# A change to a kernel

A Trainium2 kernel in raw Bass. Each change is traced through the code before it is run; then its result is given, and at the end why.

## The reference

~~~python
import numpy as np
import jax
import jax.numpy as jnp
def _softmax(x, axis=-1):
    return jax.nn.softmax(x, axis=axis)
def _gelu(x):
    return jax.nn.gelu(x, approximate=True)
def _silu(x):
    return jax.nn.silu(x)
def _sigmoid(x):
    return jax.nn.sigmoid(x)
def _layernorm(x, axis=-1, eps=1e-05):
    m = jnp.mean(x, axis=axis, keepdims=True)
    v = jnp.var(x, axis=axis, keepdims=True)
    return (x - m) / jnp.sqrt(v + eps)
def _scatter_add(tgt, idx, src, axis=0):
    return tgt.at[idx].add(src)
def _segment_sum(src, seg, n):
    return jax.ops.segment_sum(src, seg, n)
kernel_name = 'mk_sandwich_d1_jaxref_r4_83e46d'
def setup_inputs(seed: int=0):
    np.random.seed(seed)
    _w = jnp.asarray
    def _L0_attn_setup():
        import jax, jax.numpy as jnp
        import numpy as np
        D_MODEL = 256
        NUM_HEADS = 16
        HEAD_DIM = D_MODEL // NUM_HEADS
        key = jax.random.key(seed)
        ks = jax.random.split(key, 5)
        B, S = (1, 1024)
        scale = 0.02
        return {'x': jax.random.normal(ks[0], (B, S, D_MODEL), dtype=jnp.float32), 'w_q': jax.random.normal(ks[1], (D_MODEL, D_MODEL), dtype=jnp.float32) * scale, 'w_k': jax.random.normal(ks[2], (D_MODEL, D_MODEL), dtype=jnp.float32) * scale, 'w_v': jax.random.normal(ks[3], (D_MODEL, D_MODEL), dtype=jnp.float32) * scale, 'w_o': jax.random.normal(ks[4], (D_MODEL, D_MODEL), dtype=jnp.float32) * scale}
    _L0_attn_in = _L0_attn_setup()
    def _L0_ffn_setup():
        import jax, jax.numpy as jnp
        import numpy as np
        DIM = 256
        def _reference_tuple_inner(x, W_r, W_k, W_v, mu_r, mu_k):
            B, T, C = x.shape
            x_prev = jnp.concatenate([jnp.zeros((B, 1, C), x.dtype), x[:, :-1, :]], axis=1)
            xr = mu_r * x + (1.0 - mu_r) * x_prev
            xk = mu_k * x + (1.0 - mu_k) * x_prev
            r = jax.nn.sigmoid(jnp.einsum('btc,dc->btd', xr, W_r))
            k = jnp.einsum('btc,dc->btd', xk, W_k)
            k_act = jnp.square(jax.nn.relu(k))
            out = r * jnp.einsum('btc,dc->btd', k_act, W_v)
            new_state = x[:, -1, :]
            return (out, new_state)
        key = jax.random.key(seed)
        ks = jax.random.split(key, 6)
        B, T, C = (8, 512, DIM)
        x = jax.random.normal(ks[0], (B, T, C), dtype=jnp.float32)
        s = 1.0 / np.sqrt(C)
        W_r = jax.random.uniform(ks[1], (C, C), jnp.float32, -s, s)
        W_k = jax.random.uniform(ks[2], (C, C), jnp.float32, -s, s)
        W_v = jax.random.uniform(ks[3], (C, C), jnp.float32, -s, s)
        mu_r = jax.random.uniform(ks[4], (C,), jnp.float32)
        mu_k = jax.random.uniform(ks[5], (C,), jnp.float32)
        return {'x': x, 'W_r': W_r, 'W_k': W_k, 'W_v': W_v, 'mu_r': mu_r, 'mu_k': mu_k}
    _L0_ffn_in = _L0_ffn_setup()
    _d = {'L0_attn_x': _L0_attn_in['x'], 'L0_attn_w_q': _L0_attn_in['w_q'], 'L0_attn_w_k': _L0_attn_in['w_k'], 'L0_attn_w_v': _L0_attn_in['w_v'], 'L0_attn_w_o': _L0_attn_in['w_o'], 'L0_ffn_W_r': _L0_ffn_in['W_r'], 'L0_ffn_W_k': _L0_ffn_in['W_k'], 'L0_ffn_W_v': _L0_ffn_in['W_v'], 'L0_ffn_mu_r': _L0_ffn_in['mu_r'], 'L0_ffn_mu_k': _L0_ffn_in['mu_k']}
    _x0 = _d['L0_attn_x']
    _d['L0_attn_x'] = jax.random.normal(jax.random.fold_in(jax.random.key(seed), 1), (8, 1024, 256), dtype=_x0.dtype)
    del _x0
    return _d
def reference(L0_attn_x, L0_attn_w_q, L0_attn_w_k, L0_attn_w_v, L0_attn_w_o, L0_ffn_W_r, L0_ffn_W_k, L0_ffn_W_v, L0_ffn_mu_r, L0_ffn_mu_k):
    def _L0_attn_ref(x, w_q, w_k, w_v, w_o):
        import jax, jax.numpy as jnp
        import numpy as np
        D_MODEL = 256
        NUM_HEADS = 16
        HEAD_DIM = D_MODEL // NUM_HEADS
        B, S, _ = x.shape
        q = x @ w_q.T
        k = x @ w_k.T
        v = x @ w_v.T
        q = q.reshape(B, S, NUM_HEADS, HEAD_DIM)
        k = k.reshape(B, S, NUM_HEADS, HEAD_DIM)
        v = v.reshape(B, S, NUM_HEADS, HEAD_DIM)
        scale = HEAD_DIM ** (-0.5)
        scores = jnp.einsum('bqhd,bkhd->bhqk', q, k) * scale
        weights = jax.nn.softmax(scores, axis=-1)
        out = jnp.einsum('bhqk,bkhd->bqhd', weights, v)
        concat = out.reshape(B, S, D_MODEL)
        return concat @ w_o.T
    def _L0_ffn_ref(x, W_r, W_k, W_v, mu_r, mu_k):
        import jax, jax.numpy as jnp
        import numpy as np
        DIM = 256
        def _reference_tuple_inner(x, W_r, W_k, W_v, mu_r, mu_k):
            B, T, C = x.shape
            x_prev = jnp.concatenate([jnp.zeros((B, 1, C), x.dtype), x[:, :-1, :]], axis=1)
            xr = mu_r * x + (1.0 - mu_r) * x_prev
            xk = mu_k * x + (1.0 - mu_k) * x_prev
            r = jax.nn.sigmoid(jnp.einsum('btc,dc->btd', xr, W_r))
            k = jnp.einsum('btc,dc->btd', xk, W_k)
            k_act = jnp.square(jax.nn.relu(k))
            out = r * jnp.einsum('btc,dc->btd', k_act, W_v)
            new_state = x[:, -1, :]
            return (out, new_state)
        return _reference_tuple_inner(x, W_r, W_k, W_v, mu_r, mu_k)[0]
    x = L0_attn_x
    x = x + _layernorm(_L0_attn_ref(_layernorm(x, axis=-1), L0_attn_w_q, L0_attn_w_k, L0_attn_w_v, L0_attn_w_o), axis=-1)
    x = x + _layernorm(_L0_ffn_ref(_layernorm(x, axis=-1), L0_ffn_W_r, L0_ffn_W_k, L0_ffn_W_v, L0_ffn_mu_r, L0_ffn_mu_k), axis=-1)
    return x
_drawn_inputs = setup_inputs
def setup_inputs(seed=0):
    import zlib
    import numpy as np
    out = dict(_drawn_inputs(seed))
    spreads = {}
    factors = {}
    for name, (base, spread) in spreads.items():
        noise = np.random.default_rng([zlib.crc32(name.encode()), seed]).standard_normal(out[name].shape)
        drawn = base * np.exp(spread * noise) if base else spread * noise
        out[name] = jnp.asarray(drawn.astype(out[name].dtype))
    for name, factor in factors.items():
        out[name] = (out[name] * factor).astype(out[name].dtype)
    return out
~~~

## The kernel

This version passes the check below.

~~~python
from contextlib import ExitStack
import collections
import itertools
import concourse.bass as bass
import numpy as np
from concourse import mybir
F32 = mybir.dt.float32
F32R = mybir.dt.float32r
BF16 = mybir.dt.bfloat16
I32 = mybir.dt.int32
ALU = mybir.AluOpType
ACT = mybir.ActivationFunctionType
AX = mybir.AxisListType
B, S, D, H = 8, 1024, 256, 16
EPS = 1e-5
SCALE = 0.25
RANGE = 40.0
TERMS = ((0, 0), (0, 1), (1, 0))
REST = "rest"
Q_RUNS = ((0, 0, 1), (1, 0, 2))
K_RUNS = ((0, 0, 2), (2, 0, 1))
ROWS, SHIFT = 50, 48
W_NAMES = ("wq", "wk", "wv", "wo", "wkf", "wvf", "wr")
class Engine:
    def __init__(self, sem):
        self.sem, self.n, self.queue = sem, 0, []
    def op(self, fn, *waits):
        self.n += 1
        self.queue.append((fn, waits, self.sem, 1))
        return (self.sem, self.n)
    def last(self):
        return (self.sem, self.n)
    def quiet(self, fn, *waits):
        self.queue.append((fn, waits, None, 0))
    def dma(self, fn, counter, *waits):
        counter[1] += 16
        self.queue.append((fn, waits, counter[0], 16))
        return (counter[0], counter[1])
def sandwich_kernel(nc, x, wpack, consts, out):
    with ExitStack() as ctx:
        def sb(name, shape, dt=F32):
            return ctx.enter_context(nc.sbuf_tensor(name, shape, dt))
        def sem(name):
            return ctx.enter_context(nc.semaphore(name))
        WH = sb("WH", [128, 7, 2, 256], F32R)
        WL = sb("WL", [128, 7, 2, 256], F32R)
        ident = sb("ident", [128, 128])
        mask = sb("mask", [128, 128])
        mu = sb("mu", [128, 4])
        ones = sb("ones", [128, 1])
        half = sb("half", [128, 8])
        xA = sb("xA", [128, 8, 256])
        xB = [sb(f"xB{i}", [128, 4, 256]) for i in range(2)]
        xnT = [sb(f"xnT{i}", [128, 2, 1024], F32R) for i in range(2)]
        A = sb("A", [128, 1024])
        Bf = [sb(f"B{i}", [128, 1024], F32R) for i in range(2)]
        C = [sb(f"C{i}", [128, 1024], F32R) for i in range(2)]
        Z = sb("Z", [128, 2, 516])
        CC = sb("CC", [128, 2, 16, 32])
        On = sb("On", [128, 512])
        T = [sb(f"T{i}", [128, 512]) for i in range(2)]
        cT = [sb(f"cT{i}", [128, 1024], F32R) for i in range(2)]
        parts = [[sb(f"p{i}{j}", [128, 512])[:, :] for j in range(2)] for i in range(2)]
        parts.append([CC[:, :, :, :].rearrange("p m y r -> p (m y r)")[:, j * 512:j * 512 + 512] for j in range(2)])
        parts.append([Z[:, :, :].rearrange("p a b -> p (a b)")[:, j * 512:j * 512 + 512] for j in range(2)])
        scratch = [sb(f"scratch{i}", [128, 512]) for i in range(3)]
        QS = [sb(f"QS{i}", [128, 2, 1024], F32R) for i in range(4)]
        KS = [sb(f"KS{i}", [128, 2, 1024], F32R) for i in range(4)]
        PT = [sb(f"PT{i}", [128, 4, 512]) for i in range(2)]
        V = [sb(f"V{i}", [128, 8, 16, 17]) for i in range(2)]
        st = sb("st", [128, 8, 6])
        mv = sb("mv", [128, 8, 2])
        ve = sb("ve", [128, 8])
        rs1 = sb("rs1", [128, 8])
        sth = sb("sth", [128, 4, 6])
        mvh = sb("mvh", [128, 4, 2])
        veh = sb("veh", [128, 4])
        rsh = sb("rsh", [128, 4])
        rec = sb("rec", [128, 16])
        gsm = sb("gsm", [128, 8])
        carry = sb("carry", [128, 2])
        flag = sb("flag", [1, 1], I32)
        mx = sb("mx", [128, 32])
        PS = [ctx.enter_context(nc.psum_tensor(f"S{i}", [128, 2, 512], F32)) for i in range(2)]
        PO = ctx.enter_context(nc.psum_tensor("O", [128, 512], F32))
        PM = [ctx.enter_context(nc.psum_tensor(f"M{i}", [128, 512], F32)) for i in range(3)]
        pe, act, dve, pool = (Engine(sem(f"s_{n}")) for n in ("pe", "act", "dve", "pool"))
        sp = Engine(None)
        s_const = [sem("s_const"), 0]
        s_w = [[sem(f"s_w{i}"), 0] for i in range(4)]
        s_xa = [[sem(f"s_xa{i}"), 0] for i in range(2)]
        s_xb = [[sem(f"s_xb{i}"), 0] for i in range(2)]
        s_out = [[sem(f"s_out{i}"), 0] for i in range(2)]
        s_qk = [[sem(f"s_qk{i}"), 0] for i in range(4)]
        s_first = [[sem(f"s_first{i}"), 0] for i in range(2)]
        s_scr = [[sem(f"s_scr{i}"), 0] for i in range(4)]
        scr = nc.dram_tensor("scr", [2, 16, 2, 16, 1024], F32, kind="Internal").ap()
        scr_half = [nc.dram_tensor(f"scr{n}", [2, 8, 2, 16, 512], F32, kind="Internal").ap() for n in range(2)]
        stored, scr_read = {}, {}
        g_pe, g_dve, g_sp = sem("g_pe"), sem("g_dve"), sem("g_sp")
        state = {"xA_read": None, "qk_read": None, "ln1": {}}
        x_here = {}
        def load_xa(b):
            for g in range(2):
                x_here[b, g] = sp.dma(lambda e, g=g: e.dma_start(
                    xA[:, 4 * g:4 * g + 4, :], x[b, g * 512:g * 512 + 512, :].rearrange("(t p) c -> p t c", p=128)),
                    s_xa[g], state["xA_read"])
        load_xa(0)
        sp.dma(lambda e: e.dma_start(ident[:, :], consts[:, 0:128]), s_const)
        sp.dma(lambda e: e.dma_start(mask[:, :], consts[:, 128:256]), s_const)
        c_here = sp.dma(lambda e: e.dma_start(mu[:, :], wpack[:, 3584:3588]), s_const)
        stage = {}
        xb_flat = [xB[i][:, :, :].rearrange("p t c -> p (t c)") for i in range(2)]
        for dst, names in ((A, ("wq", "wk")), (xb_flat[0], ("wv", "wo")), (xb_flat[1], ("wkf", "wvf")),
                           (T[0], ("wr",))):
            n = W_NAMES.index(names[0])
            tok = sp.dma(lambda e, dst=dst, n=n, k=len(names): e.dma_start(
                dst[:, 0:512 * k], wpack[:, 512 * n:512 * (n + k)]), s_w[n // 2])
            for k, name in enumerate(names):
                stage[name] = (dst[:, 512 * k:512 * k + 512], tok)
        pool.op(lambda e: e.memset(ones[:, :], 1.0))
        half_set = pool.op(lambda e: e.memset(half[:, :], -0.5))
        rows_set = {}
        def shift_rows(i):
            for a in range(2):
                rows = slice(64 * a + 32, 64 * a + 64)
                t = pool.op(lambda e, rows=rows: e.memset(KS[i][rows, :, :].bitcast(F32), 1.0), pool.last())
                rows_set[i] = pool.op(lambda e, rows=rows: e.memset(QS[i][rows, :, :].bitcast(F32), 0.0), t)
        for i in range(2):
            v_ones = dve.op(lambda e, i=i: e.memset(V[i][:, :, :, 16:17], 1.0))
        po_set = dve.op(lambda e: e.memset(PO[:, :], 1.0))
        bank_free = [[], [], []]
        waiting = []
        tile, took, now = [[], []], [0.0, 0.0], [None, None]
        step_now = [0]
        made = [0]
        resting = []
        class Block:
            def __init__(self, chain, half, ready, done, cost=2):
                self.chain, self.half, self.ready, self.done, self.cost = chain, half, ready, done, cost
                self.seen = None
        def until_rest(work):
            for said in work or ():
                if said == REST:
                    resting.append(work)
                    return
        def choose(age):
            behind = set()
            free = bank_free[made[0] % 3]
            for block in waiting if free is not None else ():
                if block.chain not in behind and block.seen is not None and step_now[0] >= block.seen + age:
                    waiting.remove(block)
                    block.bank = made[0] % 3
                    made[0] += 1
                    bank_free[block.bank] = None
                    return block, (*block.ready(), *free)
                behind.add(block.chain)
            return None, ()
        def begin(age):
            before = now[0]
            now[0], waits = choose(age)
            now[1] = before
            for a in range(2):
                took[a] = 0.0
                if now[a] is not None:
                    tile[a] = [(cost, fn, ()) for cost, fn in now[a].half(PM[now[a].bank], a)]
                    tile[a][0] = (*tile[a][0][:2], (now[a].token,) if a else waits)
            return bool(tile[0] or tile[1])
        def put():
            a = 0 if tile[0] and (took[0] <= took[1] or not tile[1]) else 1
            cost, fn, waits = tile[a].pop(0)
            took[a] += cost
            if tile[a]:
                pe.quiet(fn, *waits)
                return
            block = now[a]
            block.token = pe.op(fn, *waits)
            if a:
                until_rest(block.done(block.bank, PM[block.bank], block.token))
        def pump(left, age=1):
            for block in waiting:
                if block.seen is None and block.ready() is not None:
                    block.seen = step_now[0]
            while True:
                fresh = not (tile[0] or tile[1])
                if fresh and not begin(age):
                    return
                whole = max(sum(cost for cost, _, _ in tile[a]) for a in range(2))
                stop = max(took) + whole / 2 - .03 if fresh and whole > .5 else 1e9
                while (tile[0] or tile[1]) and max(took) < stop:
                    put()
                need = sum(block.cost for block in waiting) + bool(tile[0] or tile[1])
                if need < left:
                    return
                left = need + 1
        def run_all():
            while waiting or tile[0] or tile[1] or now[0] or resting:
                pump(0, 0)
                again, resting[:] = resting[:], []
                for work in again:
                    until_rest(work)
        def rows_of(a):
            return slice(64 * a, 64 * a + 64)
        def feature_half(name, mt, moving):
            n = W_NAMES.index(name)
            def half(m, a):
                rows, out = rows_of(a), []
                for k, (c, (i, j)) in enumerate(itertools.product(range(2), TERMS)):
                    w = (WH, WL)[i][rows, n, c, mt * 128:mt * 128 + 128]
                    out.append((.216, lambda e, k=k, w=w, v=moving(j, c, rows): e.matmul(
                        m[:, :], w, v, start=(a == 0 and k == 0), stop=(a == 1 and k == 5))))
                return out
            return half
        def token_half(name, still):
            n = W_NAMES.index(name)
            def half(m, a):
                rows, out = rows_of(a), []
                for k, (t, c, (i, j)) in enumerate(itertools.product(range(2), range(2), TERMS)):
                    w = (WH, WL)[j][rows, n, c, :]
                    out.append((.117, lambda e, k=k, t=t, w=w, v=still(i, c, t, rows): e.matmul(
                        m[:, t * 256:t * 256 + 256], v, w, start=(a == 0 and k == 0),
                        stop=(a == 1 and k % 6 == 5), skip_group_check=True)))
                return out
            return half
        def turn_half(src):
            def half(m, a):
                rows = rows_of(a)
                return [(.057, lambda e, t=t: e.transpose(m[:, t * 128 + 64 * a:t * 128 + 64 * a + 64],
                                                          src(t, rows), ident[rows, rows])) for t in range(4)]
            return half
        scratch_free = [[], [], []]
        lent = [0]
        def borrow():
            k = lent[0] % 3
            lent[0] += 1
            free, scratch_free[k] = scratch_free[k], None
            return k, scratch[k], free
        copier = ["act"]
        def side():
            return dve if copier[0] == "act" else pool
        def copy(dst, src, *waits):
            if copier[0] == "act":
                return act.op(lambda e: e.activation(dst, src, ACT.Copy), *waits)
            return dve.op(lambda e: e.tensor_copy(dst, src), *waits)
        v_ready = {}
        v_read = {}
        qk_ready, first_ready = {}, {}
        quad_done = {}
        part_read = [[], [], [], []]
        xnt_ready = {}
        ln1_r = {}
        def ln1_stats(b, g):
            ts = range(4 * g, 4 * g + 4)
            toks = [dve.op(lambda e, t=t: e.bn_stats(st[:, t, :], xA[:, t, :]), x_here[b, g]) for t in ts]
            for t, k in zip(ts, toks):
                d = dve.op(lambda e, t=t: e.bn_aggr(mv[:, t, :], st[:, t, :]), k)
            cols = slice(4 * g, 4 * g + 4)
            p = pool.op(lambda e, cols=cols: e.tensor_scalar(ve[:, cols], mv[:, cols, 1], EPS, None, ALU.add),
                        d, rows_set.get(3))
            ln1_r[g] = pool.op(lambda e, cols=cols: e.tensor_tensor(rs1[:, cols], ve[:, cols], half[:, cols],
                                                                    ALU.pow), p, half_set)
        def ln1_norm(b, g):
            for t in range(4 * g, 4 * g + 4):
                d = dve.op(lambda e, t=t: e.tensor_scalar(xA[:, t, :], xA[:, t, :], mv[:, t, 0:1],
                                                          rs1[:, t:t + 1], ALU.subtract, ALU.mult), ln1_r[g])
            state["ln1"][b, g] = d
        def p_turn(b, c, g):
            def ready():
                return (state["ln1"][b, g], c_here) if (b, g) in state["ln1"] else None
            def done(k, m, p):
                cols = slice(g * 512, g * 512 + 512)
                d = copy(xnT[0][:, c, cols], m[:, :], p, state["qk_read"])
                d = dve.op(lambda e: e.tensor_tensor(xnT[1][:, c, cols], m[:, :], xnT[0][:, c, cols].bitcast(F32),
                                                     ALU.subtract), d)
                bank_free[k] = [d]
                xnt_ready[b, c, g] = d
                state["xA_read"] = p
            return Block("ahead", turn_half(lambda t, rows: xA[rows, 4 * g + t, c * 128:c * 128 + 128]), ready, done, 1)
        def xnt_of(b, g, *more):
            def ready():
                found = [xnt_ready.get((b, c, g)) for c in range(2)]
                return None if None in found else (*found, *(split_of[name] for name in more))
            return ready
        def p_qk(b, i, mt, n):
            cols = slice(n * 512, n * 512 + 512)
            def done(k, m, p):
                state["qk_read"] = p
                u = i if (b, mt, n) != (0, 0, 1) else 2 + i
                hi, lo = parts[u]
                h = copy(hi.bitcast(F32R), m[:, :], p, *part_read[u])
                d = dve.op(lambda e: e.tensor_tensor(lo.bitcast(F32R), m[:, :], hi, ALU.subtract), h)
                bank_free[k] = [d]
                for j in range(2):
                    dst = scr_half[n][i, :, j, :, :] if (b, mt) == (0, 0) else scr[i, 8 * mt:8 * mt + 8, j, :, cols]
                    tok = sp.dma(lambda e, j=j, dst=dst: e.dma_start(dst, parts[u][j]), s_scr[u],
                                 (h, d)[j], *scr_read.get(mt, []))
                part_read[u] = [tok]
                stored.setdefault((b, mt), {})[u] = tok
            return Block("ahead", feature_half(("wq", "wk")[i], mt, lambda j, c, rows: xnT[j][rows, c, cols]),
                         xnt_of(b, n, "wk"), done)
        def p_v(b, g):
            def still(i, c, t, rows):
                return xnT[i][rows, c, (2 * g + t) * 128:(2 * g + t) * 128 + 128]
            def done(k, m, p):
                d = copy(
                    V[b % 2][:, 2 * g:2 * g + 2, :, 0:16],
                    m[:, :].rearrange("p (t h r) -> p t h r", t=2, h=16), p, v_read.get(b - 2), v_ones)
                bank_free[k] = [d]
                v_ready[b, g] = d
                state["qk_read"] = p
            return Block("ahead", token_half("wv", still), xnt_of(b, g // 2, "wv"), done)
        def spread(b, qd, half=None):
            waits = [*stored[b, qd // 2].values(), quad_done.get((b - 1, qd)), rows_set[qd]]
            src, cols = scr, slice(0, 1024)
            if half is not None:
                src, cols = scr_half[half], slice(512 * half, 512 * half + 512)
            for i, (dst, runs) in enumerate(((QS, Q_RUNS), (KS, K_RUNS))):
                for a, (slot, j, n) in itertools.product(range(2), runs):
                    tok = sp.dma(lambda e, i=i, dst=dst, a=a, slot=slot, j=j, n=n: e.dma_start(
                        dst[qd][64 * a + 16 * slot:64 * a + 16 * (slot + n), :, cols].bitcast(F32),
                        src[i, 4 * qd + a:4 * qd + 4:2, j:j + n, :, :].rearrange("h j r n -> (j r) h n")),
                        s_first[qd] if half == 0 else s_qk[qd], *waits)
            if half == 0:
                first_ready[qd] = tok
            else:
                qk_ready[b, qd] = tok
                scr_read[qd // 2] = (scr_read.get(qd // 2, []) + [tok])[-2:]
        C32 = sb("C32", [32, 2, 128])
        R32 = sb("R32", [32, 2, 128])
        rows_ready = {}
        gen = [0]
        last_exp = {}
        def maxima(b, qd):
            n = gen[0]
            gen[0] += 1
            exps = list(last_exp.values())
            here = qk_ready[b, qd]
            def on_pe(e):
                for w_ in exps + [here, rows_set[qd]]:
                    e.wait_ge(w_[0], w_[1])
                for u in range(32):
                    a, p, qt = u // 16, u // 8 % 2, u % 8
                    rows = slice(64 * a, 64 * a + SHIFT)
                    if u >= 2:
                        e.wait_ge(g_dve, 35 * n + u - 1)
                    for kh in range(2):
                        ins = e.matmul(PS[u % 2][:, kh, :], QS[qd][rows, p, qt * 128:qt * 128 + 128],
                                       KS[qd][rows, p, kh * 512:kh * 512 + 512], start=True, stop=True)
                    ins.then_inc(g_pe, 1)
                e.wait_ge(g_dve, 35 * n + 32)
                e.transpose(PS[0][0:32, 0, 0:128], mx[:, 0:32], ident[:, :]).then_inc(g_pe, 1)
                e.wait_ge(g_dve, 35 * n + 35)
                e.wait_ge(g_sp, 64 * (n + 1))
            rows = C32
            tmp = R32
            def on_dve(e):
                for u in range(32):
                    e.wait_ge(g_pe, 33 * n + u + 1)
                    if u == 0 and n:
                        e.wait_ge(g_pe, 33 * n)
                    e.tensor_reduce(mx[:, u:u + 1], PS[u % 2][:, :, :], AX.XY, ALU.max).then_inc(g_dve, 1)
                e.wait_ge(g_pe, 33 * n + 33)
                if n:
                    e.wait_ge(g_sp, 64 * n)
                e.tensor_scalar(tmp[:, 0, :], PS[0][0:32, 0, 0:128], -1.0, None, ALU.mult).then_inc(g_dve, 1)
                e.wait_ge(g_dve, 35 * n + 33)
                e.tensor_copy(rows[:, 0, :].bitcast(F32R), tmp[:, 0, :]).then_inc(g_dve, 1)
                e.wait_ge(g_dve, 35 * n + 34)
                e.tensor_tensor(rows[:, 1, :].bitcast(F32R), tmp[:, 0, :], rows[:, 0, :], ALU.subtract)\
                    .then_inc(g_dve, 1)
            def on_sp(e):
                e.wait_ge(g_dve, 35 * n + 35)
                e.wait_ge(rows_set[qd][0], rows_set[qd][1])
                for a, t in itertools.product(range(2), range(2)):
                    at = 64 * a + SHIFT + t
                    e.dma_start(QS[qd][at:at + 1, :, :].bitcast(F32).rearrange("a p (q n) -> a (p q) n", n=128),
                                rows[16 * a:16 * a + 16, t, :]).then_inc(g_sp, 16)
            pe.queue.append((on_pe, "if", None, 0))
            dve.queue.append((on_dve, "if", None, 0))
            sp.queue.append((on_sp, "if", None, 0))
        exp_of, pv_of, s_of = {}, {}, {}
        steps = [(b, qd, hf, kt) for b in range(B) for hf in range(2) for qd in range(4) for kt in range(8)]
        tk = {"acc_free": po_set}
        def scores(i):
            b, qd, hf, kt = steps[i]
            if kt == 0 and (b, qd) not in rows_ready:
                rows_ready[b, qd] = True
                maxima(b, qd)
            for p in range(2):
                waits = [rows_set[qd], first_ready[qd] if b == 0 and qd < 2 else None]
                if (b, hf) != (0, 0) or qd > 1 or kt > 3:
                    waits.append(qk_ready[b, qd])
                if (i - 1, p) in exp_of:
                    waits.append(exp_of[i - 1, p])
                for a in range(2):
                    rows = slice(64 * a, 64 * a + ROWS)
                    fn = lambda e, p=p, a=a, rows=rows: e.matmul(
                        PS[p][:, a, :], KS[qd][rows, p, kt * 128:kt * 128 + 128],
                        QS[qd][rows, p, hf * 512:hf * 512 + 512], start=True, stop=True)
                    if a == 0:
                        pe.quiet(fn, *waits)
                    else:
                        s_of[i, p] = pe.op(fn)
                e_fn = lambda e, p=p: e.activation(PT[i % 2][:, 2 * p:2 * p + 2, :], PS[p][:, :, :], ACT.Exp,
                                                   scale=SCALE)
                exp_of[i, p] = act.op(e_fn, s_of[i, p], pv_of.get(i - 2))
                last_exp[p] = exp_of[i, p]
        def values(i):
            b, qd, hf, kt = steps[i]
            g = i // 8
            waits = [exp_of[i, 0], exp_of[i, 1], v_ready[b, kt // 2]]
            if kt == 0:
                waits.append(tk["acc_free"])
            for j in range(4):
                fn = lambda e, j=j: e.matmul(PO[32 * j:32 * j + 17, :], V[b % 2][:, kt, 4 * qd + j, :],
                                             PT[i % 2][:, j, :], start=(kt == 0), stop=(kt == 7))
                if j < 3:
                    pe.quiet(fn, *waits)
                    waits = []
                else:
                    pv_of[i] = pe.op(fn)
            v_read[b] = pv_of[i]
            quad_done[b, qd] = pv_of[i]
            if kt == 7:
                until_rest(quad(g, qd))
        def quad(g, qd):
            at, half = T[g % 2], qd % 2
            view = at[:, :].rearrange("p (y r) -> p y r", r=32)
            d = act.op(lambda e: e.activation(On[:, :], PO[:, :], ACT.Copy), pv_of[8 * g + 7], tk.get("On_read"))
            tk["acc_free"] = d
            yield REST
            d = dve.op(lambda e: e.transpose(at[:, :], On[:, :]), d, tk.get(("T", g % 2)), split_of["wr"])
            tk["On_read"] = d
            d = dve.op(lambda e: e.reciprocal(rec[:, :], view[:, :, 16]), d, tk.get("rec_read"))
            over = rec[:, :].unsqueeze(2).to_broadcast([128, 16, 16])
            d = dve.op(lambda e: e.tensor_tensor(CC[:, qd // 2, :, 16 * half:16 * half + 16], view[:, :, 0:16], over,
                                                 ALU.mult), d, tk.get("CC_read"), *part_read[2])
            tk["rec_read"] = tk["T", g % 2] = d
            if not half:
                return
            yield REST
            cols = slice(512 * (qd // 2), 512 * (qd // 2) + 512)
            d = dve.op(lambda e: e.transpose(at[:, :], CC[:, qd // 2, :, :].rearrange("p y r -> p (y r)")), d)
            tk["CC_read"] = d
            d = copy(cT[0][:, cols], at[:, :], d, tk.get("cT_read"))
            d = side().op(lambda e: e.tensor_tensor(cT[1][:, cols], at[:, :], cT[0][:, cols].bitcast(F32),
                                                    ALU.subtract), d)
            tk["T", g % 2] = tk["cT", g // 4, qd // 2] = d
        xb_ready = {}
        out_done = [None, None]
        def load_xb(u):
            b, hf = u // 2, u % 2
            xb_ready[u] = sp.dma(lambda e: e.dma_start(
                xB[hf][:, :, :], x[b, hf * 512:hf * 512 + 512, :].rearrange("(t p) c -> p t c", p=128)),
                s_xb[hf], out_done[hf], split_of["wr"])
        At = A[:, :].rearrange("p (t c) -> p t c", t=4)
        def have(*keys, more=(), queued=()):
            def ready():
                found = [tk.get(key) for key in keys]
                if None in found or not all(key in tk for key in queued):
                    return None
                return (*found, *(split_of[name] for name in more))
            return ready
        def norm_stats(g, src, *ready):
            toks = [dve.op(lambda e, t=t: e.bn_stats(sth[:, 2 * g + t, :], src(t)), *ready) for t in range(2)]
            for t in range(2):
                d = dve.op(lambda e, t=t: e.bn_aggr(mvh[:, 2 * g + t, :], sth[:, 2 * g + t, :]), toks[t])
            ts = slice(2 * g, 2 * g + 2)
            p = pool.op(lambda e: e.tensor_scalar(veh[:, ts], mvh[:, ts, 1], EPS, None, ALU.add), d)
            r = pool.op(lambda e: e.tensor_tensor(rsh[:, ts], veh[:, ts], half[:, 0:2], ALU.pow), p)
            return r, d
        def normed(n, dst, src, *waits):
            return dve.op(lambda e: e.tensor_scalar(dst, src, mvh[:, n, 0:1], rsh[:, n:n + 1],
                                                    ALU.subtract, ALU.mult), *waits)
        def o_y(u, g):
            hf = u % 2
            def done(k, m, p):
                tk["cT_read"] = p
                r, d0 = norm_stats(g, lambda t: m[:, t * 256:t * 256 + 256], p)
                yield REST
                for t in range(2):
                    d = normed(2 * g + t, At[:, 2 * g + t, :], m[:, t * 256:t * 256 + 256], r, d0,
                               tk.get("A_free"))
                bank_free[k] = [d]
                ts = slice(2 * g, 2 * g + 2)
                q = dve.op(lambda e: e.tensor_tensor(xB[hf][:, ts, :], xB[hf][:, ts, :], At[:, ts, :], ALU.add),
                           d, xb_ready[u])
                r, d0 = norm_stats(g, lambda t: xB[hf][:, 2 * g + t, :], q)
                yield REST
                for t in range(2):
                    n = 2 * g + t
                    d = normed(n, At[:, n, :], xB[hf][:, n, :], r, d0)
                tk["xn2", u, g] = d
            def still(i, c, t, rows):
                return cT[i][rows, c * 512 + (2 * g + t) * 128:c * 512 + (2 * g + t) * 128 + 128]
            return Block("behind", token_half("wo", still), have(("cT", u, 0), ("cT", u, 1), more=("wr",)), done)
        def o_z(u, c):
            def done(k, m, p):
                tk["A_read"] = p
                d = copy(Z[:, c, 1:513], m[:, :], p, tk.get("Z_read"), *(part_read[3] if u == 0 else ()))
                bank_free[k] = [d]
                if u % 2 == 0:
                    d0 = dve.op(lambda e: e.memset(Z[:, c, 0:1], 0.0), tk.get("Z_read"))
                else:
                    d0 = dve.op(lambda e: e.tensor_copy(Z[:, c, 0:1], carry[:, c:c + 1]), tk["carry", c])
                tk["carry", c] = dve.op(lambda e: e.tensor_copy(carry[:, c:c + 1], Z[:, c, 512:513]), d, d0)
                tk["z", c] = [d, d0]
                if c:
                    yield from mix(u)
            return Block("behind", turn_half(lambda t, rows: At[rows, t, c * 128:c * 128 + 128]),
                         have(("xn2", u, 0), ("xn2", u, 1)), done, 1)
        def mix(u):
            lent_to = []
            def for_k(c):
                z, zp = Z[:, c, 1:513], Z[:, c, 0:512]
                cols = slice(c * 512, c * 512 + 512)
                k1, diff, f1 = borrow()
                d = dve.op(lambda e: e.tensor_tensor(diff[:, :], z, zp, ALU.subtract), *tk["z", c], *f1)
                k = dve.op(lambda e: e.scalar_tensor_tensor(
                    out=A[:, cols], in0=diff[:, :], scalar=mu[:, 2 + c:3 + c], in1=zp,
                    op0=ALU.mult, op1=ALU.add), d, tk["A_read"], c_here)
                d = copy(C[0][:, cols], A[:, cols], k, tk.get("C_read"))
                tk["xk", u, c] = side().op(lambda e: e.tensor_tensor(
                    C[1][:, cols], A[:, cols], C[0][:, cols].bitcast(F32), ALU.subtract), d)
                lent_to.append((k1, diff, k))
            def for_r(c, k1, diff, k):
                cols = slice(c * 512, c * 512 + 512)
                k = dve.op(lambda e: e.scalar_tensor_tensor(
                    out=diff[:, :], in0=diff[:, :], scalar=mu[:, c:c + 1], in1=Z[:, c, 0:512],
                    op0=ALU.mult, op1=ALU.add), k)
                tk["mixed", c] = k
                d = copy(Bf[0][:, cols], diff[:, :], k, tk.get("B_read"))
                d = dve.op(lambda e: e.tensor_tensor(Bf[1][:, cols], diff[:, :], Bf[0][:, cols].bitcast(F32),
                                                     ALU.subtract), d)
                scratch_free[k1] = [d]
                tk["xr", u, c] = d
            for c in range(2):
                yield REST
                for_k(c)
            for c in range(2):
                yield REST
                for_r(c, *lent_to[c])
        def o_k(u, mt):
            def done(k, m, p):
                k1, r, f1 = borrow()
                d = dve.op(lambda e: e.tensor_scalar(r[:, :], m[:, :], 0.0, None, ALU.max), p, *f1)
                bank_free[k] = [d]
                tk["sq", mt] = k1, r, side().op(lambda e: e.tensor_tensor(r[:, :], r[:, :], r[:, :], ALU.mult), d)
                if not mt:
                    return
                for t in range(2):
                    yield REST
                    part(t, p)
            def part(t, p):
                k1, r, q = tk["sq", t]
                cols = slice(t * 512, t * 512 + 512)
                d = copy(C[0][:, cols], r[:, :], q, p)
                d = dve.op(lambda e: e.tensor_tensor(C[1][:, cols], r[:, :], C[0][:, cols].bitcast(F32),
                                                     ALU.subtract), d)
                scratch_free[k1] = [d]
                tk["kact", u, t] = d
            return Block("behind", feature_half("wkf", mt, lambda j, c, rows: C[j][rows, c * 512:c * 512 + 512]),
                         have(("xk", u, 0), ("xk", u, 1), more=("wkf",), queued=(("xr", u, 0),) * mt), done)
        def sig_of(u, g):
            if u == 2 * B - 1:
                return PT[0][:, g, :]
            return Z[:, :, :].rearrange("p a b -> p (a b)")[:, g * 512:g * 512 + 512]
        def o_r(u, g):
            def done(k, m, p):
                tk["B_read"] = p
                sg = sig_of(u, g)
                z_free = [tk["mixed", 0], tk["mixed", 1], tk["carry", 0], tk["carry", 1]]
                if u == 2 * B - 1:
                    z_free = [pv_of[len(steps) - 1]]
                d = act.op(lambda e: e.activation(sg, m[:, :], ACT.Tanh, scale=0.5), p, *z_free)
                bank_free[k] = [d]
                tk["sig", u, g] = d
            def still(i, c, t, rows):
                return Bf[i][rows, c * 512 + (2 * g + t) * 128:c * 512 + (2 * g + t) * 128 + 128]
            return Block("behind", token_half("wr", still), have(("xr", u, 0), ("xr", u, 1), more=("wr",)), done)
        def o_v(u, g):
            b, hf = u // 2, u % 2
            def done(k, m, p):
                tk["C_read"] = p
                cols = slice(g * 512, g * 512 + 512)
                d = dve.op(lambda e: e.scalar_tensor_tensor(
                    out=A[:, cols], in0=sig_of(u, g), scalar=1.0, in1=m[:, :], op0=ALU.add, op1=ALU.mult), p,
                    tk["sig", u, g], tk["xk", u, 0], tk["xk", u, 1])
                bank_free[k] = [d]
                tk["Z_read"] = d
                r, d0 = norm_stats(g, lambda t: At[:, 2 * g + t, :], d)
                yield REST
                for t in range(2):
                    n = 2 * g + t
                    d = normed(n, At[:, n, :], At[:, n, :], r, d0)
                ts = slice(2 * g, 2 * g + 2)
                q = side().op(lambda e: e.tensor_tensor(xB[hf][:, ts, :], xB[hf][:, ts, :], At[:, ts, :], ALU.add),
                              d)
                tk["A_free"] = q
                if u == 2 * B - 1:
                    out_done[hf] = sp.dma(lambda e: e.dma_start(
                        out[b, hf * 512 + g * 256:hf * 512 + g * 256 + 256, :].rearrange("(t p) c -> p t c", p=128),
                        xB[hf][:, ts, :]), s_out[hf], q)
                elif g == 1:
                    out_done[hf] = sp.dma(lambda e: e.dma_start(
                        out[b, hf * 512:hf * 512 + 512, :].rearrange("(t p) c -> p t c", p=128),
                        xB[hf][:, :, :]), s_out[hf], tk["added", hf], q)
                tk["added", hf] = q
            def still(i, c, t, rows):
                return C[i][rows, c * 512 + (2 * g + t) * 128:c * 512 + (2 * g + t) * 128 + 128]
            return Block("behind", token_half("wvf", still), have(("kact", u, 0), ("kact", u, 1), more=("wvf",), queued=(("sig", u, g),)),
                         done)
        FIRST = "V2 V3 Q10 K10 Q11 K11"
        EVEN = "T00 T10 T01 T11 y0 y1 z0 z1 k0 k1 r0 r1 v0 v1 Q00 K00 Q01 K01 V0 V1"
        ODD = "y0 y1 z0 z1 k0 k1 r0 r1 v0 v1 Q10 K10 Q11 K11 V2 V3"
        LN1_AT = (2, 6, 13, 16)
        SPREAD_AT = (12, 18, 26)
        def block(b, u, word):
            at = [int(d) for d in word[1:]]
            if word[0] in "TQKV":
                if b == B:
                    return
                waiting.append(p_turn(b, *at) if word[0] == "T" else p_v(b, *at) if word[0] == "V" else
                               p_qk(b, "QK".index(word[0]), *at))
            elif u >= 0:
                waiting.append({"y": o_y, "z": o_z, "k": o_k, "r": o_r, "v": o_v}[word[0]](u, *at))
        def split_weights(names):
            for name in names:
                n = W_NAMES.index(name)
                src, here = stage[name]
                hi = WH[:, n, :, :].rearrange("p a b -> p (a b)")
                lo = WL[:, n, :, :].rearrange("p a b -> p (a b)")
                if name == "wvf":
                    d = dve.op(lambda e, src=src: e.tensor_scalar(src, src, 0.5, None, ALU.mult), here)
                    d = copy(hi, src, d)
                else:
                    d = copy(hi, src, here)
                split_of[name] = dve.op(lambda e, lo=lo, src=src, hi=hi: e.tensor_tensor(lo, src, hi.bitcast(F32),
                                                                                      ALU.subtract), d)
        split_of = {}
        for g in range(2):
            ln1_stats(0, g)
        for g in range(2):
            ln1_norm(0, g)
        split_weights(["wq", "wk"])
        for i in range(2):
            shift_rows(i)
        for words in ("T00 T10", "Q00 K00 T01 T11"):
            for word in words.split():
                block(0, 0, word)
            run_all()
        spread(0, 0, 0)
        for word in ("Q01", "K01"):
            block(0, 0, word)
        run_all()
        spread(0, 0, 1)
        load_xa(1)
        spread(0, 1, 0)
        spread(0, 1, 1)
        for i in range(2, 4):
            shift_rows(i)
        m0, m1 = PM[0], PM[1]
        for n, m in ((0, m0), (1, m1)):
            for t in range(2):
                for k in range(2):
                    wt = stage[("wq", "wk")[n]][0][:, k * 256 + t * 128:k * 256 + t * 128 + 128]
                    fn = lambda e, m=m, t=t, k=k, wt=wt: e.matmul(m[:, t * 128:t * 128 + 128], wt, wt,
                                                                  start=(k == 0), stop=(k == 1))
                    last = pe.op(fn, stage["wq"][1], *bank_free[0], *bank_free[1])
        ks, temp, fs = borrow()
        gram = temp[:, 0:256]
        for t in range(2):
            d = dve.op(lambda e, t=t: e.tensor_tensor(gram[:, t * 128:t * 128 + 128],
                                                      m0[:, t * 128:t * 128 + 128], mask[:, :], ALU.mult),
                       last, c_here, *fs)
        d = dve.op(lambda e: e.tensor_tensor(temp[:, 256:512], m1[:, 0:256], gram, ALU.mult), d)
        d = dve.op(lambda e: e.tensor_reduce(gsm[:, 0:2], temp[:, 256:512].rearrange("p (t n) -> p t n", t=2),
                                             AX.X, ALU.add), d)
        last = pe.op(lambda e: e.matmul(m0[:, 0:2], mask[:, :], gsm[:, 0:2], start=True, stop=True), d)
        lim = (RANGE / (SCALE * D)) ** 2
        d = dve.op(lambda e: e.tensor_scalar(gsm[:, 2:4], m0[:, 0:2], lim, None, ALU.is_lt), last)
        last = pe.op(lambda e: e.matmul(m1[0:1, 0:2], ones[:, :], gsm[:, 2:4], start=True, stop=True),
                     d, half_set)
        d = dve.op(lambda e: e.tensor_reduce(gsm[0:1, 4:5], m1[0:1, 0:2], AX.X, ALU.add), last)
        flagged = dve.op(lambda e: e.tensor_scalar(flag[0:1, 0:1], gsm[0:1, 4:5], 255.5, None, ALU.is_lt), d)
        bank_free[0], bank_free[1], scratch_free[ks] = [flagged], [flagged], [flagged]
        split_weights(["wv"])
        for word in ("V0", "V1"):
            block(0, 0, word)
        run_all()
        copier[0] = "dve"
        scores(0)
        for u in range(2 * B):
            b, hf = u // 2, u % 2
            if u == 0:
                for word in FIRST.split():
                    block(0, -1, word)
            for word in (EVEN, ODD)[hf].split():
                block(b + 1, u - 1, word)
            for s in range(32):
                i = step_now[0] = 32 * u + s
                if i + 1 < len(steps):
                    scores(i + 1)
                if s == 8:
                    load_xb(u)
                rested, resting[:] = resting[:], []
                pump(0 if u == 0 and s < 8 else 31 - s)
                values(i)
                go = 2
                for work in rested[:go]:
                    until_rest(work)
                resting[:0] = rested[go:]
                if u == 0 and 3 <= s < 7:
                    split_weights([W_NAMES[s]])
                if (u, s) == (0, 9):
                    spread(0, 2)
                    spread(0, 3)
                if u == 0 and s in (2, 3, 4, 5):
                    (ln1_stats, ln1_norm)[s % 2](1, s // 2 - 1)
                if b + 2 < B and (hf, s) == (0, 20):
                    load_xa(b + 2)
                if hf == 1 and s in LN1_AT and b + 2 < B:
                    k = LN1_AT.index(s)
                    (ln1_stats, ln1_norm)[k % 2](b + 2, k // 2)
                if b + 1 < B and hf == 1 and s in SPREAD_AT:
                    spread(b + 1, SPREAD_AT.index(s))
            if b + 1 < B and hf == 1:
                spread(b + 1, 3)
        copier[0] = "act"
        for word in "y0 y1 z0 z1 k0 k1 r0 r1 v0 v1".split():
            block(B, 2 * B - 1, word)
        run_all()
        program = ctx.enter_context(nc.Block())
        def play(e, eng):
            reg = None
            waited = {}
            for fn, waits, sm, by in eng.queue:
                if isinstance(waits, str):
                    if reg is None:
                        e.wait_ge(flagged[0], flagged[1])
                        reg = e.value_load(flag[0:1, 0:1], min_val=0, max_val=1)
                    with e.If(reg):
                        fn(e)
                    continue
                need = {}
                for wt in waits:
                    if wt is not None:
                        key = wt[0].name
                        if need.get(key, (None, 0))[1] < wt[1]:
                            need[key] = wt
                for key, wt in need.items():
                    if waited.get(key, 0) < wt[1]:
                        waited[key] = wt[1]
                        e.wait_ge(wt[0], wt[1])
                ins = fn(e)
                if sm is not None:
                    ins.then_inc(sm, by)
        @program.sync
        def _(e):
            play(e, sp)
            for c in s_scr:
                e.wait_ge(c[0], c[1])
            for hf in range(2):
                e.wait_ge(s_out[hf][0], s_out[hf][1])
        @program.gpsimd
        def _(e):
            play(e, pool)
        @program.scalar
        def _(e):
            play(e, act)
        @program.vector
        def _(e):
            play(e, dve)
        @program.tensor
        def _(e):
            play(e, pe)
def kernel(**inputs):
    import numpy as _np
    import concourse.bacc as _bacc
    from concourse import mybir as _mybir
    from concourse.bass_utils import run_bass_kernel_spmd as _run
    def rows(a, order=_np.arange(256)):
        return _np.ascontiguousarray(_np.asarray(a).T[order].reshape(2, 128, 256).transpose(1, 0, 2)).reshape(128, 512)
    names = ["L0_attn_w_q", "L0_attn_w_k", "L0_attn_w_v", "L0_attn_w_o", "L0_ffn_W_k", "L0_ffn_W_v",
             "L0_ffn_W_r"]
    mus = [_np.asarray(inputs[n]).reshape(2, 128).T for n in ("L0_ffn_mu_r", "L0_ffn_mu_k")]
    turned = _np.arange(256).reshape(2, 2, 4, 16).transpose(0, 2, 1, 3).reshape(256)
    packed = [rows(inputs[n], turned) if n == "L0_attn_w_o" else rows(inputs[n]) for n in names]
    wpack = _np.ascontiguousarray(_np.concatenate(packed + mus, axis=1))
    p = _np.arange(128)
    consts = _np.concatenate([(p[:, None] == p[None, :]), (p[:, None] // 16 == p[None, :] // 16)],
                             axis=1).astype(_np.float32)
    arrays = {"x_dram": _np.ascontiguousarray(inputs["L0_attn_x"]), "w_dram": wpack, "c_dram": consts}
    nc = _bacc.Bacc("TRN2", target_bir_lowering=False, num_devices=1, dynamic_dma_scratch_size=256)
    args = [nc.dram_tensor(n, a.shape, _mybir.dt.from_np(a.dtype), kind="ExternalInput").ap()
            for n, a in arrays.items()]
    args.append(nc.dram_tensor("out_dram", (B, S, D), _mybir.dt.float32, kind="ExternalOutput").ap())
    sandwich_kernel(nc, *args)
    r = _run(nc, [arrays], core_ids=[0])
    return _np.asarray(r.results[0]["out_dram"])
~~~

## The check

Each version is built for the chip and then run in the instruction-level simulator with its race detector on. The run must end, and the outputs must be finite and agree with the reference within bounds. A version can fail by a data race, a semaphore race, a deadlock, NaN or inf, wrong values, a read of memory that it has not written, or a refusal by the build. The simulator fills memory that was never written with NaN and refuses most reads of bytes that still belong to an earlier tile.

## Change 1, to the kernel above

~~~diff
--- before.py
+++ after.py
@@ -132,11 +132,11 @@
         bank_free = [[], [], []]
         waiting = []
         tile, took, now = [[], []], [0.0, 0.0], [None, None]
-        step_now = [0]
+        step_now, due = [0], [0.0]
         made = [0]
         resting = []
         class Block:
-            def __init__(self, chain, half, ready, done, cost=2):
+            def __init__(self, chain, half, ready, done, cost=1.35):
                 self.chain, self.half, self.ready, self.done, self.cost = chain, half, ready, done, cost
                 self.seen = None
         def until_rest(work):
@@ -177,25 +177,30 @@
             block.token = pe.op(fn, *waits)
             if a:
                 until_rest(block.done(block.bank, PM[block.bank], block.token))
-        def pump(left, age=1):
+        def pump(left, most=1.1, age=1):
             for block in waiting:
                 if block.seen is None and block.ready() is not None:
                     block.seen = step_now[0]
-            while True:
-                fresh = not (tile[0] or tile[1])
-                if fresh and not begin(age):
-                    return
-                whole = max(sum(cost for cost, _, _ in tile[a]) for a in range(2))
-                stop = max(took) + whole / 2 - .03 if fresh and whole > .5 else 1e9
-                while (tile[0] or tile[1]) and max(took) < stop:
+            todo = sum(block.cost for block in waiting) + max(sum(op[0] for op in ops) for ops in tile)
+            due[0] = min(due[0] + todo / left, most) if left else 1e9
+            short = False
+            while due[0] > (.06 if tile[0] or tile[1] else .4):
+                if not (tile[0] or tile[1]):
+                    if not begin(age):
+                        return
+                    brief = max(sum(op[0] for op in ops) for ops in tile) < .5
+                    if brief and short and left:
+                        due[0] = 0
+                    short = brief
+                before = max(took)
+                while True:
                     put()
-                need = sum(block.cost for block in waiting) + bool(tile[0] or tile[1])
-                if need < left:
-                    return
-                left = need + 1
+                    if not (tile[0] and tile[1]) or abs(took[0] - took[1]) < .05:
+                        break
+                due[0] -= max(took) - before
         def run_all():
             while waiting or tile[0] or tile[1] or now[0] or resting:
-                pump(0, 0)
+                pump(0, age=0)
                 again, resting[:] = resting[:], []
                 for work in again:
                     until_rest(work)
@@ -275,7 +280,7 @@
                 bank_free[k] = [d]
                 xnt_ready[b, c, g] = d
                 state["xA_read"] = p
-            return Block("ahead", turn_half(lambda t, rows: xA[rows, 4 * g + t, c * 128:c * 128 + 128]), ready, done, 1)
+            return Block("ahead", turn_half(lambda t, rows: xA[rows, 4 * g + t, c * 128:c * 128 + 128]), ready, done, .23)
         def xnt_of(b, g, *more):
             def ready():
                 found = [xnt_ready.get((b, c, g)) for c in range(2)]
@@ -508,7 +513,7 @@
                 if c:
                     yield from mix(u)
             return Block("behind", turn_half(lambda t, rows: At[rows, t, c * 128:c * 128 + 128]),
-                         have(("xn2", u, 0), ("xn2", u, 1)), done, 1)
+                         have(("xn2", u, 0), ("xn2", u, 1)), done, .23)
         def mix(u):
             lent_to = []
             def for_k(c):
@@ -704,7 +709,10 @@
                 if s == 8:
                     load_xb(u)
                 rested, resting[:] = resting[:], []
-                pump(0 if u == 0 and s < 8 else 31 - s)
+                if u == 0 and s < 8:
+                    pump(1, 1.4)
+                else:
+                    pump(max(31 - s, 1))
                 values(i)
                 go = 2
                 for work in rested[:go]:
~~~

### Trace

1. The diff, in its order.
 - `step_now, due`: a new Python list, no chip memory.
 - `Block` default cost goes from 2 to 1.35.
 - `pump`: issue is metered by `due[0]`, with arguments `most` and `age`. It decides when TensorE work reaches the three `PM` banks.
 - `run_all`: `pump(0, age=0)`.
 - `p_turn` and `o_z`: cost .23.
 - The main loop: `pump(1, 1.4)` for the first eight steps, then `pump(max(31 - s, 1))`.
 No operand, shape or allocation changes.

2. Can a tile cut at a new place break accumulation? `begin` still runs only when both `tile` lists are empty. It puts half 0 of the new block beside half 1 of the previous one. Half 1 carries `(now[a].token,)`, so two row tiles of one bank do not overlap. The companion half is in another `PM` bank. `start=(a == 0 and k == 0)` stays first, because half 1 of a block is only built in a later `begin`. Score and value matmuls placed between pieces write `PS` and `PO`, whose banks are separate. The Trainium skill's PSUM page says matmul writes land in issue order and `first_mm` clears its own bank; both leave an interrupted `PM` group intact.

3. Does the inner loop ever call `put` with nothing? After each `put` it breaks unless both lists hold work, and the outer condition leads to `begin` when both are empty. `max(sum(...))` over an empty list is 0. With `left` 0, `due` is 1e9, so `run_all` drains until `begin` returns false; the next `pump` caps `due` at `most`. The preamble is issued in full as before.

4. Start-up, u=0. `values` indexes `v_ready[0, 2]` at s=4 and `[0, 3]` at s=6, and `spread(0, 2)` at s=9 takes whatever `stored[0, 1]` holds. Blocks are seen at s=0 and start at s=1.
 - With 1.4 per step: V2 half 0 at s=1 (12 x .117 = 1.404), V3 half 0 with V2 half 1 but for its last matmul at s=2, Q10 with V3 half 1 at s=3.
 - Then one round of 1.296 per step: K10/Q10 at 4, Q11/K10 at 5, K11/Q11 at 6, and K11 half 1 at 7.
 - V2 and V3 are recorded at s=3, and all four stored entries by 7.
 Each bank is recycled from the block three places earlier, already done. These lookups are met.

5. The T blocks follow on the same chain. Their `done` reads `state["qk_read"]` after K11's `done` has set it. The brief rule slows them to about one round per step, which finishes near s=11; `load_xa(2)` at s=20 therefore sees the last T token in `xA_read`. In later even halves they head the queue.

6. A middle odd half. Work is 2.7 + .46 + 8.1 + 8.1 = 19.4, about .63 per step.
 - y0 can begin at s=3, and y1 ends near 9.
 - The gaps while y1 rests take K10, Q11, K11, so the four stored entries exist near s=15, ahead of `spread(b + 1, 2)` at 26.
 - V2 and V3 fill the wait before k0 and finish near 22; their use is in the following half.
 - Q00 to K01 belong to the even half before, ahead of s=12.

7. There is no forced drain at s=31 any more: `max(31 - s, 1)` leaves a tail. Which Python-time tokens could then be stale? `load_xb` at s=8 captures `out_done[hf]`; an `o_v` that had not reached its end by then would leave the load unordered with the output store. Similarly `copy(cT[0]...)` captures `tk.get("cT_read")`.

8. The hardest case is u=14 and u=15, since `block` returns for b == B and no ahead blocks raise the rate: 11.26/31 is about .36 per step.
 - Entering u=14, about .35 of v1/v0 remains. v1 half 1 then runs alone from s=1 to 4, and its rest sets `out_done[0]` at s=5, before the load at 8.
 - y0 half 0 takes s=5 to 7, y1 with y0 half 1 takes 8 to 11, y1 half 1 takes 12 to 14.
 - Two rests give `xn2` at 16. z is seen at 17, issued at 18 and 19, and `mix` rests at 20 to 23.
 - k0 begins at 23, with the rate now near 1.0. k1 is done at 26, `kact` at 28, v0 begins at 30 and v1 at 31.

9. u=15 inherits about .7 of that round. It finishes at s=1, v1 half 1 runs at about .43 per step from s=2 to 5, and its rest executes at s=6. `load_xb(15)` comes at s=8, so `out_done[1]` is the store of u=13. The margin is about two steps, and the estimate of `due` is rounded.

10. `cT_read` in u=15: y0 starts after that tail, and y1 ends near s=15 or 16. Quadrant 1 ends in `values` at s=15. Its first rest resumes at 16, and the second at 17, after that step's pump, and only then is the `cT` wait captured. So the write follows y1's token, with one or two steps to spare. In u=14 the same point is s=14 against 17.

11. Other tokens crossing a half: `A_free` is set by v1's rest before y0's normalisation runs. `Z_read`, `C_read` and `B_read` are kept by the order of the behind chain. The statistics slots `mvh` and `rsh` are rewritten only after the earlier normalisation was queued, and the pool write waits on a later VectorE token. After u=15, `run_all` empties everything.

12. Forecast: every lookup and captured token appears to be in place. The riskiest access is the load into `xB[1]` at u=15, s=8; it is closed by `out_done[hf]`, set near s=6 from the `o_v` rest. The residual doubt is a schedule slip of a few steps, which would be a data race. A pass is expected.

Verdict before the run: it passes the check (chance of passing: 75 in 100).

### Result

The version passed the check. It also gave the right result on a Trainium2 chip.

## Why change 1 passed

A near version produced NaN or inf:

~~~text
NonfiniteError: scr has 16384 nan elements, 50%
~~~

From that version to this one:

~~~diff
--- before.py
+++ after.py
@@ -133,5 +133,5 @@
         waiting = []
         tile, took, now = [[], []], [0.0, 0.0], [None, None]
-        step_now, due, MOST = [0], [0.0], 1.1
+        step_now, due = [0], [0.0]
         made = [0]
         resting = []
@@ -178,10 +178,10 @@
             if a:
                 until_rest(block.done(block.bank, PM[block.bank], block.token))
-        def pump(left, age=1):
+        def pump(left, most=1.1, age=1):
             for block in waiting:
                 if block.seen is None and block.ready() is not None:
                     block.seen = step_now[0]
             todo = sum(block.cost for block in waiting) + max(sum(op[0] for op in ops) for ops in tile)
-            due[0] = min(due[0] + todo / left, MOST) if left else 1e9
+            due[0] = min(due[0] + todo / left, most) if left else 1e9
             short = False
             while due[0] > (.06 if tile[0] or tile[1] else .4):
@@ -201,5 +201,5 @@
         def run_all():
             while waiting or tile[0] or tile[1] or now[0] or resting:
-                pump(0, 0)
+                pump(0, age=0)
                 again, resting[:] = resting[:], []
                 for work in again:
@@ -710,5 +710,8 @@
                     load_xb(u)
                 rested, resting[:] = resting[:], []
-                pump(1 if u == 0 and s < 8 else max(31 - s, 1))
+                if u == 0 and s < 8:
+                    pump(1, 1.4)
+                else:
+                    pump(max(31 - s, 1))
                 values(i)
                 go = 2
~~~

The fragile place is start-up. `spread(0, 2)` at `(u, s) == (0, 9)` waits on `*stored[b, qd // 2].values()`: whatever stores the host loop has issued by then, with no test that all are there. The rule comes from the code: Q11 and K11 must both have run `done` before that call.

Six rounds end Q11: three of 12 x .117 = 1.404 and three of 6 x .216 = 1.296, together 8.1. The blocks are seen at s=0 and start at s=1. `pump(1, 1.4)` allows up to 9.8 over s=1 to 7, so Q11 is stored by s=6 and K11 by 7.

The near version capped those steps at `MOST` = 1.1, nominally 7.7, and then dropped to `max(31 - s, 1)`, about .43 at each of s=8 and 9. That nominal sum, 8.56, would reach 8.1, but `min` drops what a step leaves over, and no round begins while `due` is .4 or less: at s=3 it stops with .398 unspent. Counted through the code, about 7.24 is issued by s=7, and after the pump of s=9 one matmul of Q11's half 1 is still left, so its `done` has not run. Its message fits. The first `spread` transfer reads two heads, one j, 16 rows and 1024 columns of `scr`: 32768 elements. One missing 512-column half is 16384, 50%. That is a Q store; the message names no transfer, but by the count above it is Q11. Had K alone been missing, its first run with `n` = 2 would read 65536 elements.

Later halves have the same unguarded `spread`; there the four blocks finish well before `SPREAD_AT` by the trace's estimate.

The trace in hindsight. The forecast was right. Step 4 decided it: it saw that `spread(0, 2)` takes whatever `stored[0, 1]` holds, and its rounds recount correctly: all four blocks have issued their stores by s=7. Its "all four stored entries", and the same words in step 6, are false: with `u = i` the dictionary `stored[b, 1]` has two keys, and Q11 and K11 overwrite the tokens of Q10 and K10 on the same semaphores, so the later token covers the earlier. Step 12 misplaced the weight: "The riskiest access is the load into `xB[1]`". The near version's run shows that the unguarded read of `scr` at start-up is what broke, at a cap of 1.1 instead of 1.4. Steps 6 and 8 to 10 rest on rounded values of `due`; their totals 19.4 and 11.26 recount, the step numbers in them are estimates. The pass settles the doubt of a late schedule slip in steps 9, 10 and 12 for this build.

To carry over. When a change meters the rate at which host code issues blocks, add up the work due before each fixed step that collects their tokens, as `spread` does from `stored`, and compare it with what the meter really issues by then: the cap summed over the steps is only nominal, because the remainder of a step is lost.
